# A change to a kernel

A Trainium2 kernel in raw Bass. Each change is traced through the code before it is run; then its result is given, and at the end why.

## The inputs

From the reference program:

~~~python
kernel_name = 'mk_flamingo_gated_d4_seqx_r8_6b1b33'
~~~

The reference program's inputs, by name, type and shape:

~~~text
x: float32 [4, 256, 256]
ctx_2048: float32 [4, 512, 256]
mask_BxS2_ik0: int32 [4, 512]
mask_BxS2_bk0: bool [4, 512]
g_xattn: float32 [4]
g_ffn: float32 [4]
L0_xattn_Wq: float32 [256, 256]
L0_xattn_bq: float32 [256]
L0_xattn_Wk: float32 [256, 256]
L0_xattn_bk: float32 [256]
L0_xattn_Wv: float32 [256, 256]
L0_xattn_bv: float32 [256]
L0_xattn_Wo: float32 [256, 256]
L0_xattn_bo: float32 [256]
L0_xattn_ln_gamma: float32 [256]
L0_xattn_ln_beta: float32 [256]
L0_xattn_residual_scale: float32 []
L0_ffn_gate_w: float32 [8, 256]
L0_ffn_w_gate: float32 [8, 256, 176]
L0_ffn_w_up: float32 [8, 256, 176]
L0_ffn_w_down: float32 [8, 176, 256]
L0_ffn_shgate_w: float32 [256]
L0_ffn_shw_gate: float32 [256, 352]
L0_ffn_shw_up: float32 [256, 352]
L0_ffn_shw_down: float32 [352, 256]
L1_ffn_router_w: float32 [256, 8]
L1_ffn_shared_gate: float32 [256, 256]
L1_ffn_shared_up: float32 [256, 256]
L1_ffn_shared_down: float32 [256, 256]
L1_ffn_w_gate: float32 [8, 256, 128]
L1_ffn_w_up: float32 [8, 256, 128]
L1_ffn_w_down: float32 [8, 128, 256]
L2_xattn_wq: float32 [256, 256]
L2_xattn_bq: float32 [256]
L2_xattn_wkv: float32 [512, 256]
L2_xattn_bkv: float32 [512]
L2_xattn_wp: float32 [256, 256]
L2_xattn_bp: float32 [256]
L2_ffn_up_weight: float32 [1024, 256]
L2_ffn_down_weight: float32 [256, 1024]
L2_ffn_up_scale: float32 [1024]
L2_ffn_down_scale: float32 [256]
L2_ffn_output_scale: float32 [1]
L3_xattn_context_lens: int32 [1]
L3_xattn_Wq: float32 [256, 256]
L3_xattn_bq: float32 [256]
L3_xattn_gq: float32 [256]
L3_xattn_Wk: float32 [256, 256]
L3_xattn_bk: float32 [256]
L3_xattn_gk: float32 [256]
L3_xattn_Wv: float32 [256, 256]
L3_xattn_bv: float32 [256]
L3_xattn_Wk_img: float32 [256, 256]
L3_xattn_bk_img: float32 [256]
L3_xattn_gk_img: float32 [256]
L3_xattn_Wv_img: float32 [256, 256]
L3_xattn_bv_img: float32 [256]
L3_xattn_Wo: float32 [256, 256]
L3_xattn_bo: float32 [256]
L3_ffn_gate_w: float32 [16, 256]
L3_ffn_w1: float32 [16, 352, 256]
L3_ffn_w2: float32 [16, 256, 176]
L3_ffn_shared_w1: float32 [704, 256]
L3_ffn_shared_w2: float32 [256, 352]
~~~

## The kernel

This version passes the check below. Parts that the changes do not touch are left out, as marked.

~~~python
from contextlib import ExitStack
import numpy as np
import concourse.bass as bass
from concourse import mybir
F32 = mybir.dt.float32
F32R = mybir.dt.float32r
I32 = mybir.dt.int32
U8 = mybir.dt.uint8
ACT = mybir.ActivationFunctionType
ALU = mybir.AluOpType
AX = mybir.AxisListType
P = 128
D = 256
KC = D // P
B = 4
S = 256
M = 512
T = B * S // P
QT = S // P
KT = M // P
NH = 16
HD = D // NH
NP = NH // 2
# ... lines 24 to 26 left out
HALF = 512
# ... lines 28 to 32 left out
LN_EPS = 1e-5
# ... lines 34 to 50 left out
def stage_steps(s, peak):
    a, r, d = s < B, peak and 1 <= s <= B, s >= 2
    plan = [(a, ("kv", s, 0)), (a, ("xt", s)), (r, ("neg", s - 1)), (a, ("kv", s, 1)), (a, ("kn", s, 0)),
            (r, ("re", s - 1, 0)), (a, ("st", s, 0)), (d, ("dt", s - 2, 0)), (r, ("re", s - 1, 1)),
            (a, ("tk", s, 0)), (d, ("dt", s - 2, 1)), (a, ("kn", s, 1)), (a, ("st", s, 1)), (a, ("q", s)),
# ... lines 56 to 65 stand in the diff
        steps.append(("sc", c, u))
        if u % 4 == 2 and u >= 4:
            steps.append(("wg", c, u // 4 - 1))
# ... lines 69 to 71 left out
def order(peak):
    steps = [("ln", 0)]
    for s in range(B + 2):
        stage = stage_steps(s, peak)
        if peak and s < B:
            stage += [("mx", s, h) for h in range(NH)]
# ... lines 78 to 84 left out
        for st in stage[lead:]:
# ... lines 86 to 92 left out
def uses(st):
    return [("k" if st[0] == "tk" else st[0], st[1], st[2], h) for h in range(2)]
def rings(blk, peak):
    turn, exchange = {}, {}
    for st in order(peak):
        if st[0] in ("tk", "tq", "re"):
# ... lines 99 to 101 left out
        elif st[0] == "dt":
            for part in range(2 if blk == 3 else 1):
                exchange[("dt", st[1], st[2], part)] = len(exchange)
        elif st[0] in ("xt", "ot", "wo"):
# ... lines 106 to 110 left out
def flamingo(nc, a, out):
    first = -(-nc.sbuf_base // 64) * 64
    top = [0]
    def at(name, offset, shape, dt=F32):
        return nc.alloc_sbuf_tensor_at(name, shape, dt, offset=first + offset)
# ... lines 116 to 125 left out
        return offset
    x = sb("x", [P, T, D])
    ctx_hi = sb("ctx_hi", [P, KC, B * M], F32R)
# ... lines 129 to 137 stand in the diff
    QREG = region(32768)
    qst = [at(f"queries{i}", QREG + i * 16384, [P, 2, NP, S], F32R) for i in range(2)]
    ff_s = at("ff_s", QREG, [P, 2, HALF])
# ... lines 141 to 148 left out
    probs = at("probs", PREG, [P, 3, 4, 2 * S])
# ... lines 150 to 152 left out
    pn = at("pn", KREG + 8192, [P, 2, M])
    pt_hi = at("pt_hi", KREG + 12288, [P, 2, KT, P], F32R)
    pt_lo = at("pt_lo", KREG + 16384, [P, 2, KT, P], F32R)
    ct_raw = at("ct_raw", PREG, [P, B, KC, M])
    bias_raw = at("bias_raw", PREG + 16384, [P, NB, D])
    w_hi = sb("w_hi", [P, 6, KC, D], F32R)
    WL = region(12288)
    w_lo = at("w_lo", WL, [P, 6, KC, D], F32R)
    w_raw = at("w_raw", WL, [P, 6, KC, D])
    w2_nat = at("w2_nat", WL + 4 * 2048, [P, 2, KC, D])
    w2_spread = at("w2_spread", WL, [P, 2, D])
    SREG = region(12288)
    stk = at("stack_k", SREG, [P, NH, 64], F32R)
    stq = at("stack_q", SREG + 4096, [P, 2, NH, 64], F32R)
    combine_t = at("combine_t", SREG, [P, B * S], F32R)
# ... lines 168 to 174 left out
    gate_raw = at("gate_raw", rt + 3008, [P, KC, 16])
    gate_hi = at("gate_hi", rt + 3136, [P, KC, 16], F32R)
    gate_lo = at("gate_lo", rt + 3264, [P, KC, 16], F32R)
    o_t = sb("o_t", [P, G, 2 * S])
# ... lines 179 to 182 left out
    xt_hi = sb("xt_hi", [P, KC, S], F32R)
    xt_lo = sb("xt_lo", [P, KC, S], F32R)
# ... lines 185 to 192 left out
    ident = ident_r[:, :].bitcast(F32)
    ident_raw = at("ident_raw", KREG, [P, P])
    w2_diag = at("w2_diag", KREG + 4096, [P, 4, P])
    negmax = sb("negmax", [P, 2, QT, NH, 2])
    g_all = sb("g_all", [P, 8])
    stat = sb("stat", [P, 8, 6])
    mv = sb("mv", [P, T, 2])
    ve = sb("ve", [P, T])
    rstd = sb("rstd", [P, T])
    half_neg = sb("half_neg", [P, T])
# ... lines 203 to 212 left out
    psum_cm = nc.psum_tensor("psum", [P, 8, 512], F32)
    ctx = ExitStack()
    psum = ctx.enter_context(psum_cm)
# ... lines 216 to 234 left out
        if (kind, blk) not in counted:
# ... lines 236 to 259 left out
    def link(eng, name, ins):
        chain[name] += 1
        ins.then_inc(sems[name], 1)
        eng.wait_ge(sems[name], chain[name])
    def then(ins, kind):
        ins.then_inc(sems[kind], 1)
    def passes(eng, dst, lhs, rhs, start=True, stop=True, groups=KC):
# ... lines 267 to 274 left out
    def attention(blk):
# ... lines 276 to 278 left out
        hi_steps = [e for e in sorted(exchange, key=exchange.get)
                    if e[0] == "xt" or e[0] == "ot"]
        two = blk == 3
        def w(eng, kind, n):
            if n > 0:
                eng.wait_ge(sems[kind], n + before_attention("pw" if kind[:2] == "pw" else kind, blk))
# ... lines 285 to 288 left out
        def place(b, i):
            bank = PROJ_BANKS[(5 * b + PROJ_USE[i]) % 3]
            half = D if i == 5 else 0
            return psum[:, bank, half:half + D]
        def full(b, i):
            return 5 * b + PROJ_USE[i] + 1
        def wait_proj_free(eng, b, i):
# ... lines 296 to 304 left out
            elif through_kn(pi):
# ... lines 306 to 313 left out
        def add_bias(eng, dst, mat, m=P, stop=True):
# ... lines 315 to 326 left out
        def stack_of(i):
            return stk[:, :, :] if i < 4 else stq[:, i - 4]
        def put_turned(eng, copy, u, src, kind):
            pairs, cols = slice(4 * u[3], 4 * u[3] + 4), slice(u[2] * P, (u[2] + 1) * P)
            src = src.rearrange("p (j c) -> p j c", c=P)
            if u[0] == "k":
                ins = copy(eng, kst[u[1] % 2][:, pairs, cols], src)
            else:
                for half in range(2):
# ... lines 336 to 342 stand in the diff
                    if (blk, mat) in BIAS:
                        last = add_bias(eng, dst[0:m], mat, m)
                return last
            def kv(b, kt):
                if b == 0 and kt == 0:
# ... lines 348 to 350 left out
                    elif blk == 2:
# ... lines 352 to 368 left out
            def xt(st):
                b = st[1]
                w(eng, "xn_done", b + 1)
                w(eng, "b_done", exchange[st])
                for c in range(KC):
                    for qt in range(QT):
                        last = eng.transpose(psum[:, 7, c * S + qt * P:c * S + (qt + 1) * P],
                                             xn[:, qt, c * P:(c + 1) * P], ident)
                then(last, "b_full")
            def q(b):
# ... lines 379 to 382 left out
                w(eng, "b_done", exchange[("xt", b)] + 1)
# ... lines 384 to 390 left out
            def turn_stacks(st):
                if st[0] == "tk":
                    w(eng, "kq_st", proj(st[1], st[2]) + 1)
                elif st[0] == "tq":
# ... lines 395 to 418 left out
            def ot(st):
# ... lines 420 to 427 left out
            def wo(st):
# ... lines 429 to 444 left out
            def scores(c, u):
                n = UNITS_OF_BATCH * c + u
                if u in (0, UNITS_OF_BATCH // 2):
                    wait_turned("re" if peak else "tq", c, u // 2)
# ... lines 449 to 451 left out
                for i in range(2):
                    kt = 2 * (part % 2) + i
                    last = eng.matmul(psum[:, n % 2, i * S:(i + 1) * S],
                                      kst[c % 2][:, h // 2, kt * P:(kt + 1) * P],
                                      qst[c % 2][:, h % 2, h // 2, :], start=True, stop=True,
                                      skip_group_check=True)
                then(last, "st_full")
            def maxima(b, h):
                if h == 0:
                    w(eng, "kn_done" if blk == 3 else "kq_st", 6 * (b + 1))
                if h in (0, NH // 2):
                    wait_turned("tq", b, h)
                for qt in range(QT):
                    n = QT * (NH * b + h) + qt
                    w(eng, "mx_done", n - 2)
                    last = eng.matmul(psum[:, PROJ_BANKS[n % 3], :],
                                      qst[b % 2][:, h % 2, h // 2, qt * P:(qt + 1) * P],
                                      kst[b % 2][:, h // 2, :], start=True, stop=True)
                    then(last, "mx_full")
            def weigh(c, part):
                g, half = divmod(part, 2)
                n = PARTS * c + part
                if half == 0:
# ... lines 475 to 479 left out
                if half == 0:
                    plan = [(0, 0, 0, True), (1, 1, 0, False)]
                elif two:
                    plan = [(2, 0, 0, False), (4, 0, S, False), (3, 1, S, False)]
                else:
                    plan = [(2, 0, 0, False), (3, 1, 0, False)]
                for at_, (slot, kt, col, first_) in enumerate(plan):
                    for j in range(4):
                        h = 4 * g + j
                        last = eng.matmul(psum[32 * j:32 * j + 32, 4, col:col + S],
                                          values[:, c % 2, slot, h * VW:h * VW + 32],
                                          probs[:, n % 3, j, kt * S:(kt + 1) * S],
                                          start=first_, stop=half == 1 and at_ == len(plan) - 1,
# ... lines 493 to 496 left out
            for st in steps:
                if st[0] == "kv":
                    kv(st[1], st[2])
                elif st[0] == "xt":
                    xt(st)
                elif st[0] == "q":
                    q(st[1])
                elif st[0] in ("tk", "tq", "re"):
# ... lines 505 to 510 stand in the diff
                    wo(st)
                elif st[0] == "sc":
                    scores(st[1], st[2])
                elif st[0] == "mx":
                    maxima(st[1], st[2])
                elif st[0] == "wg":
                    weigh(st[1], st[2])
        def act(eng):
            if two:
                for buf in range(2):
                    eng.activation(values[:, buf, 2, 0:NH * VW].rearrange("p (h c) -> p h c", c=VW)[:, :, HD],
# ... lines 522 to 543 left out
            def stack(b, i):
# ... lines 545 to 549 left out
                if i < 4:
# ... lines 551 to 553 left out
                    places = slice(0, 3, 2)
                else:
                    if b:
                        w(eng, "b_full", exchange[("re" if peak else "tq", b - 1, i - 4, 1)] + 1)
                    places = slice(0, 2)
# ... lines 559 to 568 left out
            def evacuate(c, g):
# ... lines 570 to 572 left out
                wd = 2 * S if two else S
                then(eng.activation(o_t[:, g, 0:wd], psum[:, 4, 0:wd], ACT.Copy), "o_done")
            for st in steps:
                if st[0] == "kv":
                    kv(st[1], st[2])
                elif st[0] == "q" and two:
                    for qt in range(QT):
                        square(st[1], 4 + qt)
                elif st[0] == "st":
                    stack(st[1], st[2])
                elif st[0] in ("tk", "tq", "re"):
# ... lines 584 to 587 left out
                elif st in hi_steps and blk != 2:
# ... lines 589 to 592 left out
                elif st[0] == "sc":
                    exponentials(st[1], st[2])
                elif st[0] == "ev":
                    evacuate(st[1], st[2])
        def pool_root(eng, n, src, dst, width, times=None):
            w(eng, "pw_in", n + 1)
            ins = eng.tensor_tensor(dst, src, half_neg[:, 0:width], ALU.pow)
            if times is not None:
# ... lines 601 to 610 stand in the diff
                    i = PROJ[st[2]]
                    pool_root(eng, n, rms[:, 1, i:i + 1], rms[:, 2, i:i + 1], 1, keep3[:, st[2]:st[2] + 1])
                    n += 1
                elif two and st[0] == "q":
                    for qt in range(QT):
                        i = PROJ[4 + qt]
                        pool_root(eng, n, rms[:, 1, i:i + 1], rms[:, 2, i:i + 1], 1)
                        n += 1
# ... lines 619 to 625 stand in the diff
                link(eng, "dve", ins)
            def ask_root(ins, key):
                then(ins, "pw_in")
                root_of[key] = roots[0]
                roots[0] += 1
            def quantize(src, qt, slot):
# ... lines 632 to 634 left out
                dl(eng.tensor_scalar(sc, sc, 1.0 / 127.0, 1e-8, ALU.mult, ALU.max))
                dl(eng.reciprocal(inv, sc))
                dl(eng.tensor_scalar(src, src, inv, MAGIC, ALU.mult, ALU.add))
                return eng.tensor_scalar(src, src, -MAGIC, 127.0, ALU.add, ALU.min)
            def ln(b):
# ... lines 640 to 643 left out
                for qt in range(QT):
                    last = eng.bn_stats(stat[:, qt, :], x[:, QT * b + qt, :])
                dl(last)
                for qt in range(QT):
                    last = eng.bn_aggr(mv[:, qt, :], stat[:, qt, :])
                dl(last)
                ask_root(eng.tensor_scalar(ve[:, 0:QT], mv[:, 0:QT, 1], LN_EPS, None, ALU.add), ("ln", b))
                w(eng, "pw_out", root_of[("ln", b)] + 1)
                for qt in range(QT):
                    ins = eng.tensor_scalar(xn[:, qt, :], x[:, QT * b + qt, :], mv[:, qt, 0:1],
                                            rstd[:, qt:qt + 1], ALU.subtract, ALU.mult)
# ... lines 655 to 658 left out
            def mean_square(n):
                w(eng, "ss_done", n + 1)
                ask_root(eng.tensor_scalar(rms[:, 1, n % 6:n % 6 + 1], rms[:, 0, n % 6:n % 6 + 1],
                                           1.0 / D, RMS_EPS, ALU.mult, ALU.add), n)
            def kn_step(b, i):
# ... lines 664 to 666 left out
                if two:
# ... lines 668 to 673 left out
                    ins = eng.scalar_tensor_tensor(dst, place(b, i), rms[:, 2, n % 6:n % 6 + 1],
                                                   rows[:, gain, :], ALU.mult, ALU.mult)
                else:
                    w(eng, "pj_full", full(b, i))
                    sc = 16 * (b % 2) + 2 * (i - 4)
                    dl(eng.scalar_tensor_tensor(dst, place(b, i), small[:, sc:sc + 1],
                                                w2_spread[:, 0, :], ALU.mult, ALU.mult))
                    ins = eng.tensor_tensor(dst, dst, rows[:, 0, :], ALU.add)
                then(ins, "kn_done")
            def stack(b, i):
# ... lines 684 to 693 left out
                if i < 4 and blk != 2:
                    cols = aug3[:, i, :] if two else aug0[:, KT * b + i:KT * b + i + 1]
# ... lines 696 to 706 left out
            def neg(b):
                w(eng, "mx_done", QT * NH * (b + 1))
                wd = 2 if two else 1
                for part in range(2):
                    for qt in range(QT):
                        st_ = stq[:, qt, :, 48:52].rearrange("p h (a two) -> p h a two", two=2)
# ... lines 713 to 716 left out
                        else:
                            ins = eng.tensor_tensor(dst, m, st_[:, :, 0:wd, 0].bitcast(F32), ALU.subtract)
# ... lines 719 to 722 left out
            def dt(b, qt):
                inv = small[:, 32:48]
                o = o_n[:, qt, :].rearrange("p (h c) -> p h c", c=HD)
                for part in range(2 if two else 1):
# ... lines 727 to 731 left out
                    if blk == 0:
                        again = small[:, 48:64]
                        dl(eng.tensor_tensor(again, total, inv, ALU.mult))
                        dl(eng.tensor_scalar(again, again, 1e-8, None, ALU.add))
                        dl(eng.reciprocal(again, again))
                        dl(eng.tensor_tensor(inv, inv, again, ALU.mult))
                    dst = o if part == 0 else o_tmp[:, :].rearrange("p (h c) -> p h c", c=HD)
                    spread = inv.rearrange("p (h one) -> p h one", one=1).to_broadcast([P, NH, HD])
                    then(eng.tensor_tensor(dst, got[:, :, 0:HD], spread, ALU.mult), "b_done")
                    w(eng, "b_done", e + 1)
                if two:
                    then(eng.tensor_tensor(o_n[:, qt, :], o_n[:, qt, :], o_tmp[:, :], ALU.add), "on_done")
                elif blk == 2:
                    then(quantize(o_n[:, qt, :], qt, 4 + 16 * (b % 2) + 2 * qt), "on_done")
            def exchange_lo(st):
# ... lines 747 to 752 left out
                else:
                    w(eng, "b_hi", hi_steps.index(st) + 1)
                    ins = eng.tensor_tensor(flat(lo), psum[:, 7, :], flat(hi).bitcast(F32), ALU.subtract)
                then(ins, "b_done")
            def wo(st):
# ... lines 758 to 760 left out
                if two:
                    for qt in range(QT):
                        xt_ = x[:, QT * b + qt, :]
# ... lines 764 to 769 stand in the diff
                    if blk == 0:
                        ins = eng.tensor_scalar(o_n[:, qt, :], src, res_scale, None, ALU.mult)
                    else:
                        sc = 4 + 16 * (b % 2) + 2 * qt
                        ins = eng.scalar_tensor_tensor(o_n[:, qt, :], src, small[:, sc:sc + 1],
                                                       w2_spread[:, 1, :], ALU.mult, ALU.mult)
                then(ins, "b_done")
                w(eng, "b_done", e + 1)
                if blk == 0:
                    eng.wait_ge(sems["d_rows0"], 32)
                    for qt in range(QT):
                        ins = eng.bn_stats(stat[:, 2 + qt, :], o_n[:, qt, :])
                    dl(ins)
                    for qt in range(QT):
                        ins = eng.bn_aggr(mv[:, 2 + qt, :], stat[:, 2 + qt, :])
                    dl(ins)
                    ask_root(eng.tensor_scalar(ve[:, 2:2 + QT], mv[:, 2:2 + QT, 1], LN_EPS, None, ALU.add),
                             ("wo", b))
                    w(eng, "pw_out", root_of[("wo", b)] + 1)
                    for qt in range(QT):
                        ins = eng.tensor_scalar(o_n[:, qt, :], o_n[:, qt, :], mv[:, 2 + qt, 0:1],
                                                rstd[:, 2 + qt:3 + qt], ALU.subtract, ALU.mult)
                    dl(ins)
                    for qt in range(QT):
                        ins = eng.tensor_tensor(o_n[:, qt, :], o_n[:, qt, :], rows[:, 0, :], ALU.mult)
                    dl(ins)
                for qt in range(QT):
                    ins = eng.tensor_tensor(o_n[:, qt, :], o_n[:, qt, :], rows[:, 1, :], ALU.add)
# ... lines 798 to 800 left out
                for qt in range(QT):
                    xt_ = x[:, QT * b + qt, :]
                    ins = eng.scalar_tensor_tensor(xt_, o_n[:, qt, :], tg, xt_, ALU.mult, ALU.add)
# ... lines 804 to 809 left out
            def maxima(b, h):
                for qt in range(QT):
# ... lines 812 to 815 left out
                    if two:
                        eng.tensor_reduce(dst[:, 0:1], bank[:, 0:IMG], AX.X, ALU.max, negate=True)
                        ins = eng.tensor_reduce(dst[:, 1:2], bank[:, IMG:M], AX.X, ALU.max, negate=True)
# ... lines 819 to 837 stand in the diff
                    for qt in range(QT):
                        mean_square(proj(st[1], 4 + qt))
                elif st[0] == "kn" and through_kn(st[2]):
                    kn_step(st[1], st[2])
                elif st[0] == "st":
                    stack(st[1], st[2])
                elif st[0] == "neg":
                    neg(st[1])
                elif st[0] in ("tk", "tq", "re"):
                    for use in uses(st)[1::2]:
                        w(eng, "b_full", exchange[use] + 1)
                        put_turned(eng, lambda e, dst, src: e.tensor_copy(dst, src), use, psum[:, 7, :],
                                   "b_done")
                elif st[0] in ("xt", "ot"):
                    exchange_lo(st)
                elif st[0] == "dt":
                    dt(st[1], st[2])
                elif st[0] == "wo":
                    wo(st)
                elif st[0] == "sc" and not peak and st[2] % 4 == 3:
                    clip(st[1], st[2] // 4)
                elif st[0] == "mx":
                    maxima(st[1], st[2])
        return pe, act, pool, dve
    def counts(f, kind):
# ... lines 863 to 867 left out
        if kind in ("f_xt", "f_hi", "f_lo"):
            return 4
        if kind in ("f_xn", "f_acc"):
            return T
        if kind in ("f_pin", "f_pout"):
# ... lines 873 to 881 left out
    def feed_forward(f):
# ... lines 883 to 891 left out
        def w(eng, kind, n):
            if isinstance(n, int) and before(kind) + n <= 0:
                return
            eng.wait_ge(sems[kind], n + before(kind))
# ... lines 896 to 905 left out
            return psum[:, t // 2, t % 2 * D:(t % 2 + 1) * D]
        def wcols(base, c0, slot):
            return lambda c: base[:, slot, c0 + c * P:c0 + (c + 1) * P]
# ... lines 909 to 914 stand in the diff
                lhs = [wcols(ff_wh, BG, slot)] + ([] if sign else [wcols(ff_wl, BG, slot)])
                then(passes(eng, psum[:, 4 + hf, :], lhs, tokens(hf)), "f_gf")
# ... lines 917 to 924 left out
            def down(n, tile, slot, hf):
# ... lines 926 to 932 left out
                for t in range(4):
                    cols = slice(t * P, (t + 1) * P)
                    last = passes(eng, acc(4 * hf + t), [lambda c: ff_hh[:, hf, cols],
                                                         lambda c: ff_hl[:, hf, cols]],
                                  rhs, start=False, stop=False, groups=1)
                then(last, "f_dd")
            def clear_sums():
# ... lines 940 to 953 stand in the diff
            w(eng, "f_lo", 4)
            if not sign:
                up(0, 0, 0)
                w(eng, "f_gl", 1)
                for t in range(T):
                    cols = slice(t * P, (t + 1) * P)
                    last = passes(eng, psum[:, 0, t * EL:(t + 1) * EL],
                                  [lambda c: ff_xh[:, c, cols], lambda c: ff_xl[:, c, cols]],
# ... lines 962 to 965 left out
                for t in range(T):
                    last = eng.transpose(psum[0:EC, 1 + t // 4, t % 4 * P:(t % 4 + 1) * P],
                                         rt_c[:, t, 0:EC], ident)
# ... lines 969 to 991 left out
        def act(eng):
# ... lines 993 to 1018 left out
            for i in range(4):
                w(eng, "f_xt", i + 1)
                hf, c = divmod(i, 2)
                then(eng.activation(ff_xh[:, c, hf * HALF:(hf + 1) * HALF], psum[:, 4 + i, :], ACT.Copy),
# ... lines 1023 to 1058 left out
            else:
                with eng.Fori(0, pairs - 1) as i:
                    step(i * 2 + 1, 1, i)
                    step(i * 2 + 2, 0, i + 1)
                step(tiles - 2, 1, pairs - 1)
# ... lines 1064 to 1073 stand in the diff
                return
            def lo(tile, slot):
                w(eng, "f_w1h", tile + 1)
                then(eng.tensor_tensor(ff_wl[:, slot, 0:2 * D], ff_raw[:, slot, 0:2 * D],
                                       ff_wh[:, slot, 0:2 * D].bitcast(F32), ALU.subtract), "f_w1r")
                w(eng, "f_w2h", tile + 1)
                then(eng.tensor_tensor(ff_wl[:, slot, 2 * D:3 * D], ff_raw[:, slot, BD:BD + D],
                                       ff_wh[:, slot, BD:BD + D].bitcast(F32), ALU.subtract), "f_w2r")
            lo(0, 0)
            if extra:
                extra()
            over_tiles(eng, lambda tile, slot, j: lo(tile, slot))
# ... lines 1086 to 1110 stand in the diff
                cols = slice(hf * HALF, (hf + 1) * HALF)
                then(eng.tensor_tensor(ff_xl[:, c, cols], psum[:, 4 + i, :], ff_xh[:, c, cols].bitcast(F32),
                                       ALU.subtract), "f_lo")
                if i == 1 and not sign:
                    w(eng, "f_gh", 1)
                    then(eng.tensor_tensor(gate_lo[:, :, :], gate_raw[:, :, :],
                                           gate_hi[:, :, :].bitcast(F32), ALU.subtract), "f_gl")
            def gated(n, hf):
                w(eng, "f_sd", n + 1)
                w(eng, "f_uf", n + 1)
                then(eng.tensor_tensor(ff_s[:, hf, :], ff_s[:, hf, :], psum[:, 6, :], ALU.mult), "f_td")
            def weighted(n, hf):
# ... lines 1123 to 1125 left out
                then(eng.tensor_tensor(ff_h[:, hf, :], ff_s[:, hf, :], psum[:, 7, :], ALU.mult), "f_hm")
            def relu(n, hf, tile, slot):
# ... lines 1128 to 1131 left out
                then(eng.tensor_scalar(ff_h[:, hf, :], psum[:, 4 + hf, :], fscale[:, slot:slot + 1], 0.0,
                                       ALU.mult, ALU.max), "f_hm")
            def half_lo(n, hf):
                w(eng, "f_hh", n + 1)
                then(eng.tensor_tensor(ff_hl[:, hf, :], ff_h[:, hf, :], ff_hh[:, hf, :].bitcast(F32),
                                       ALU.subtract), "f_hr")
            def route():
# ... lines 1139 to 1143 left out
                then(eng.tensor_tensor(p_, logits, spread(0), ALU.subtract), "f_re")
                w(eng, "f_ree", 1)
                dl(eng.tensor_reduce(rt_s[:, 1, :], p_, AX.X, ALU.add))
                dl(eng.reciprocal(rt_s[:, 2, :], rt_s[:, 1, :]))
                dl(eng.tensor_tensor(p_, p_, spread(2), ALU.mult))
# ... lines 1149 to 1156 left out
                ins = eng.tensor_tensor(rt_c[:, :, 0:E], p_, rt_o[:, :, 0:E], ALU.subtract)
                if f == 0:
                    dl(ins)
                    dl(eng.tensor_reduce(rt_s[:, 1, :], rt_c[:, :, 0:E], AX.X, ALU.add))
                    dl(eng.reciprocal(rt_s[:, 2, :], rt_s[:, 1, :]))
                    dl(eng.tensor_tensor(rt_c[:, :, 0:E], rt_c[:, :, 0:E], spread(2), ALU.mult))
                    dl(eng.tensor_scalar(rt_c[:, :, E], rt_c[:, :, E], 1.0, None, ALU.add))
                    ins = eng.reciprocal(rt_c[:, :, E], rt_c[:, :, E])
                then(ins, "f_cb")
                for i in range(2):
                    cols = slice(i * HALF, (i + 1) * HALF)
                    w(eng, "f_cth", i + 1)
                    then(eng.tensor_tensor(combine_t[32:32 + EC, cols], psum[0:EC, 1 + i, :],
                                           combine_t[0:EC, cols].bitcast(F32), ALU.subtract), "f_ctd")
            if sign:
                relu(0, 0, 0, 0)
                relu(1, 1, 0, 0)
                half_lo(0, 0)
            else:
# ... lines 1176 to 1178 left out
                gated(1, 1)
                half_lo(0, 0)
                weighted(1, 1)
# ... lines 1182 to 1193 stand in the diff
            for t in range(T):
                w(eng, "f_dd", N - 1 if t < 4 else N)
                xt_ = x[:, t, :]
                if sign:
                    dl(eng.tensor_tensor(o_n[:, t % 2, :], acc(t), rows[:, 2, :], ALU.mult))
                    ins = eng.scalar_tensor_tensor(xt_, o_n[:, t % 2, :], scal[:, 2:3], xt_, ALU.mult, ALU.add)
                else:
                    ins = eng.scalar_tensor_tensor(xt_, acc(t), g_all[:, 4 + f:5 + f], xt_, ALU.mult, ALU.add)
                then(ins, "f_acc")
            w(eng, "f_acc", T)
        def sp(eng, blocks):
# ... lines 1205 to 1212 left out
            pairs = (tiles - 2) // 2
            with eng.Fori(0, pairs) as i:
                load(i * 2 + 2, 0, i + 1)
# ... lines 1216 to 1222 stand in the diff
            wait(eng, "c_xn", b + 1)
            wait(eng, "c_lo", b)
            for c in range(KC):
                for qt in range(QT):
                    last = eng.transpose(psum[:, 3, c * S + qt * P:c * S + (qt + 1) * P],
                                         xn[:, qt, c * P:(c + 1) * P], ident)
# ... lines 1229 to 1242 left out
        def turn_p(i):
            wait(eng, "c_pn", i + 1)
            wait(eng, "c_tl", i - 1)
            for kt in range(KT):
                last = eng.transpose(psum[:, 6 + i % 2, kt * P:(kt + 1) * P],
                                     pn[:, i % 2, kt * P:(kt + 1) * P], ident)
# ... lines 1249 to 1261 left out
        for m in range(2):
            for c in range(KC):
                for r in range(2):
                    last = eng.transpose(psum[:, m, c * D + r * P:c * D + (r + 1) * P],
                                         w2_nat[:, m, r, c * P:(c + 1) * P], ident)
# ... lines 1267 to 1313 left out
    def memory_dve(eng):
        def dl(ins):
            link(eng, "dve", ins)
        def ln(b):
# ... lines 1318 to 1401 left out
    heads0, heads2, heads3 = attention(0), attention(2), attention(3)
    ff = [feed_forward(f) for f in range(4)]
# ... lines 1404 to 1408 left out
    def _(eng):
# ... lines 1410 to 1448 left out
        ff[0][4](eng, a["ff0"])
# ... lines 1450 to 1455 left out
        ff[1][4](eng, a["ff1"])
# ... lines 1457 to 1464 left out
        ff[2][4](eng, a["ff2"])
# ... lines 1466 to 1469 left out
        ff[3][4](eng, a["ff3"])
# ... lines 1471 to 1476 left out
    def _(eng):
        then(eng.memset(bias_raw[:, :, :], 0.0), "z_done")
        eng.memset(half_neg[:, :], -0.5)
        link(eng, "pool", eng.memset(values[:, :, :, :], 0.0))
        for buf in range(2):
            one = values[:, buf, 0:4, 0:NH * VW].rearrange("p s (h c) -> p s h c", c=VW)[:, :, :, HD]
            eng.memset(one, 1.0)
        eng.wait_ge(sems["d_small"], 16 * 7)
        for buf in range(2):
            mixed = values[:, buf, 4, 0:NH * VW].rearrange("p (h c) -> p h c", c=VW)[:, :, HD]
            ins = eng.tensor_copy(mixed, not_img[:, 2:3].to_broadcast([P, NH]))
        then(ins, "v_init")
        for b in range(1, B):
            eng.wait_ge(sems["ct_h"], b + 1)
# ... lines 1491 to 1497 stand in the diff
                link(eng, "pool", eng.tensor_copy(w_hi[:, m], w_raw[:, m]))
# ... lines 1499 to 1509 stand in the diff
        def w_part(m):
            eng.wait_ge(sems[f"d_w0{m}"], 16)
# ... lines 1512 to 1528 left out
        heads0[1](eng)
        ff[0][1](eng)
        memory_act(eng)
        ff[1][1](eng)
        heads2[1](eng)
        ff[2][1](eng)
        heads3[1](eng)
        ff[3][1](eng)
    @block.vector
    def _(eng):
        def w_part(n, m):
            eng.wait_ge(sems["w0_h"], n)
            then(eng.tensor_tensor(w_lo[:, m], w_raw[:, m], w_hi[:, m].bitcast(F32), ALU.subtract), "w0_l")
# ... lines 1542 to 1547 left out
        then(eng.tensor_tensor(ctx_lo[:, :, 0:M], ct_raw[:, 0], ctx_hi[:, :, 0:M].bitcast(F32), ALU.subtract),
             "ct_l0")
        eng.wait_ge(sems["bias_h"], 1)
        for r in (32, 96):
            then(eng.tensor_tensor(bias[r:r + 1], bias_raw[r:r + 1], bias[r:r + 1].bitcast(F32),
                                   ALU.subtract), "bias_l")
# ... lines 1554 to 1557 left out
        link(eng, "dve", eng.tensor_scalar(aug0[:, :], mask_i[:, :], 0.5, 1.0, ALU.is_gt, ALU.subtract))
        link(eng, "dve", eng.tensor_scalar(aug0[:, :], aug0[:, :], -FAR, None, ALU.mult))
        lens, none = small[:, 0:1], small[:, 1:2]
        link(eng, "dve", eng.tensor_copy(lens, lens_i[:, :]))
        link(eng, "dve", eng.tensor_scalar(none, lens, 0.5, None, ALU.is_lt))
        keep = small[:, 4:8]
        link(eng, "dve", eng.tensor_scalar(keep, text_at, lens, none, ALU.is_lt, ALU.max))
        link(eng, "dve", eng.tensor_scalar(keep, keep, 1.0, -FAR, ALU.subtract, ALU.mult))
# ... lines 1566 to 1569 left out
        link(eng, "dve", eng.tensor_scalar(keep3[:, :], not_img, none, None, ALU.mult))
        then(eng.tensor_scalar(keep3[:, :], keep3[:, :], -1.0, 1.0, ALU.mult, ALU.add), "aug_done")
        eng.wait_ge(sems["aug_done"], 1)
        eng.wait_ge(sems["g_tanh"], 1)
# ... lines 1574 to 1601 stand in the diff
    import concourse.bacc as bacc
    from concourse.bass_utils import run_bass_kernel_spmd
    v = {name: np.ascontiguousarray(value) for name, value in inputs.items()}
    def chunks(m):
        return m.reshape(KC, P, -1).transpose(1, 0, 2)
    def tiles_of(f, gate, up, down):
# ... lines 1608 to 1614 left out
        for t in range(n):
            cols = slice(t * P, (t + 1) * P)
            out[t, :, BG:BG + D] = chunks(gate[:, cols]).reshape(P, D)
            out[t, :, BU:BU + D] = chunks(up[:, cols]).reshape(P, D)
            out[t, :, BD:BD + D] = down[cols]
            select = (owner[None, cols] == np.arange(32)[:, None]).astype(np.float32)
# ... lines 1621 to 1626 left out
    arrays["x"] = v["x"].reshape(B * S, D)
# ... lines 1628 to 1640 left out
    arrays["ident"] = np.eye(P, dtype=np.float32)
# ... lines 1642 to 1685 left out
~~~

## The check

Each version is built for the chip and then run in the instruction-level simulator with its race detector on. The run must end, and the outputs must be finite and agree with the reference within bounds. A version can fail by a data race, a semaphore race, a deadlock, NaN or inf, wrong values, a read of memory that it has not written, or a refusal by the build. The simulator fills memory that was never written with NaN and refuses most reads of bytes that still belong to an earlier tile.

## Change 1, to the kernel above

~~~diff
--- before.py
+++ after.py
@@ -56,10 +56,11 @@
             (a, ("kn", s, 4)), (a, ("kn", s, 5)), (a, ("tk", s, 1)), (a, ("st", s, 4)), (a, ("st", s, 5)),
             (a, ("kv", s, 2)), (a, ("tq", s, 0)), (a, ("kn", s, 2)), (d, ("ot", s - 2)), (a, ("st", s, 2)),
             (a, ("tq", s, 1)), (a, ("kv", s, 3)), (a, ("tk", s, 2)), (d, ("wo", s - 2)), (a, ("kn", s, 3)),
-            (a, ("st", s, 3)), (s + 1 < B, ("ln", s + 1)), (a, ("tk", s, 3))]
+            (a, ("st", s, 3)), (s + 1 < B, ("ln", s + 1)), (a, ("tk", s, 3)),
+            (s == B, ("early",))]
     return [st for there, st in plan if there]
 COST = {"kv": 2.0, "xt": 0.8, "neg": 0.5, "re": 1.8, "kn": 0.3, "st": 0.6, "tk": 1.7, "q": 1.5, "dt": 1.0,
-        "ot": 0.8, "tq": 1.8, "ln": 0.8, "wo": 1.2, "mx": 1.25}
+        "ot": 0.8, "tq": 1.8, "ln": 0.8, "wo": 1.2, "mx": 1.25, "early": 4.0}
 def head_steps(c):
     steps = []
     for u in range(UNITS_OF_BATCH):
@@ -129,9 +130,9 @@
     ctx_lo = sb("ctx_lo", [P, KC, B * M], F32R)
     KREG = region(32768)
     kst = [at(f"keys{i}", KREG + i * 16384, [P, NP, M], F32R) for i in range(2)]
-    ff_xh = at("ff_xh", KREG, [P, KC, B * S], F32R)
-    ff_xl = at("ff_xl", KREG + 8192, [P, KC, B * S], F32R)
-    ff_xn = at("ff_xn", KREG + 16384, [P, T, D])
+    ff_xn = at("ff_xn", KREG, [P, T, D])
+    ff_xh = at("ff_xh", KREG + 8192, [P, KC, B * S], F32R)
+    ff_xl = at("ff_xl", KREG + 16384, [P, KC, B * S], F32R)
     cn_raw = at("cn_raw", KREG + 24576, [P, 2, KT, D])
     mask_u8 = at("mask_u8", KREG, [P, B, M], U8)
     mask_row = at("mask_row", KREG + 2048, [P, M], F32R)
@@ -336,7 +337,7 @@
                     rows_ = slice(64 * half, 64 * half + 64)
                     ins = copy(eng, qst[u[1] % 2][rows_, half, pairs, cols], src[rows_])
             then(ins, kind)
-        def pe(eng):
+        def pe(eng, early):
             def project(mats, dst, mm_lhs):
                 for mat, m in mats:
                     last = passes(eng, dst[0:m], mm_lhs(m), parts(mat), stop=False)
@@ -505,6 +506,8 @@
                     turn_stacks(st)
                 elif st[0] == "dt":
                     dt(st[1], st[2])
+                    if st[1:] == (B - 1, QT - 1):
+                        early(eng)
                 elif st[0] == "ot":
                     ot(st)
                 elif st[0] == "wo":
@@ -601,10 +604,12 @@
                 link(eng, "pool", ins)
                 ins = eng.tensor_tensor(dst, dst, times, ALU.mult)
             then(ins, "pw_out")
-        def pool(eng):
+        def pool(eng, early):
             n = 0
             for st in steps:
-                if st[0] == "ln":
+                if st[0] == "early":
+                    early(eng)
+                elif st[0] == "ln":
                     pool_root(eng, n, ve[:, 0:QT], rstd[:, 0:QT], QT)
                     n += 1
                 elif two and st[0] == "kv":
@@ -619,7 +624,7 @@
                 elif blk == 0 and st[0] == "wo":
                     pool_root(eng, n, ve[:, 2:2 + QT], rstd[:, 2:2 + QT], QT)
                     n += 1
-        def dve(eng):
+        def dve(eng, early):
             roots = [0]
             root_of = {}
             def dl(ins):
@@ -764,6 +769,7 @@
                         ins = eng.scalar_tensor_tensor(xt_, psum[:, 7, qt * S:(qt + 1) * S], tg, xt_,
                                                        ALU.mult, ALU.add)
                     then(ins, "b_done")
+                    w(eng, "b_done", e + 1)
                     return
                 for qt in range(QT):
                     src = psum[:, 7, qt * S:(qt + 1) * S]
@@ -819,19 +825,24 @@
                     else:
                         ins = eng.tensor_reduce(dst[:, 0:1], bank, AX.X, ALU.max, negate=True)
                     then(ins, "mx_done")
-            eng.memset(stk[:, :, 48:64].bitcast(F32), 0.0)
-            dl(eng.memset(stq[:, :, :, 48:64].bitcast(F32), 0.0))
-            if blk == 2:
-                eng.memset(stk[:, :, 48:50].bitcast(F32), 1.0)
-            dl(eng.memset(stq[:, :, :, 52:53].bitcast(F32), 1.0))
-            for half in range(2):
-                for buf in range(2):
-                    r = 64 * (1 - half)
-                    ins = eng.memset(qst[buf][r:r + 64, half].bitcast(F32), 0.0)
-            dl(ins)
+            def prepare():
+                eng.memset(stk[:, :, 48:64].bitcast(F32), 0.0)
+                dl(eng.memset(stq[:, :, :, 48:64].bitcast(F32), 0.0))
+                if blk == 2:
+                    eng.memset(stk[:, :, 48:50].bitcast(F32), 1.0)
+                dl(eng.memset(stq[:, :, :, 52:53].bitcast(F32), 1.0))
+                for half in range(2):
+                    for buf in range(2):
+                        r = 64 * (1 - half)
+                        ins = eng.memset(qst[buf][r:r + 64, half].bitcast(F32), 0.0)
+                dl(ins)
             for st in steps:
                 if st[0] == "ln":
                     ln(st[1])
+                    if st[1] == 0:
+                        prepare()
+                elif st[0] == "early":
+                    early(eng)
                 elif st[0] == "kv" and two:
                     mean_square(proj(st[1], st[2]))
                 elif st[0] == "q" and two:
@@ -909,6 +920,35 @@
         def tokens(hf):
             return [lambda c: ff_xh[:, c, hf * HALF:(hf + 1) * HALF],
                     lambda c: ff_xl[:, c, hf * HALF:(hf + 1) * HALF]]
+        FIRST = (0, 6, T)
+        def turn_tokens(eng, hf):
+            for c in range(KC):
+                for t in range(4):
+                    if c == 0:
+                        w(eng, "f_xn", 4 * hf + t + 1)
+                    last = eng.transpose(psum[:, 4 + 2 * hf + c, t * P:(t + 1) * P],
+                                         ff_xn[:, 4 * hf + t, c * P:(c + 1) * P], ident)
+                then(last, "f_xt")
+        def roots(eng, i):
+            w(eng, "f_pin", i + 1)
+            tiles_ = slice(FIRST[i], FIRST[i + 1])
+            then(eng.tensor_tensor(rstd[:, tiles_], ve[:, tiles_], half_neg[:, tiles_], ALU.pow), "f_pout")
+        def normalize(eng, i):
+            tiles_ = range(FIRST[i], FIRST[i + 1])
+            for t in tiles_:
+                last = eng.bn_stats(stat[:, t, :], x[:, t, :])
+            link(eng, "dve", last)
+            for t in tiles_:
+                last = eng.bn_aggr(mv[:, t, :], stat[:, t, :])
+            link(eng, "dve", last)
+            cols = slice(FIRST[i], FIRST[i + 1])
+            then(eng.tensor_scalar(ve[:, cols], mv[:, cols, 1], LN_EPS, None, ALU.add), "f_pin")
+            w(eng, "f_pout", i + 1)
+            for t in tiles_:
+                then(eng.tensor_scalar(ff_xn[:, t, :], x[:, t, :], mv[:, t, 0:1], rstd[:, t:t + 1],
+                                       ALU.subtract, ALU.mult), "f_xn")
+            w(eng, "f_xn", FIRST[i + 1])
+        early = (lambda eng: turn_tokens(eng, 0), lambda eng: roots(eng, 0), lambda eng: normalize(eng, 0))
         def pe(eng):
             def gate(n, slot, hf):
                 w(eng, "f_hm" if sign else "f_sd", n - 1)
@@ -940,14 +980,7 @@
                 for bank in range(4):
                     eng.matmul(psum[:, bank, :], zeros, ff_xh[:, 0, 0:HALF], start=True, stop=False,
                                skip_group_check=True)
-            for hf in range(2):
-                for c in range(KC):
-                    for t in range(4):
-                        if c == 0:
-                            w(eng, "f_xn", 4 * hf + t + 1)
-                        last = eng.transpose(psum[:, 4 + 2 * hf + c, t * P:(t + 1) * P],
-                                             ff_xn[:, 4 * hf + t, c * P:(c + 1) * P], ident)
-                    then(last, "f_xt")
+            turn_tokens(eng, 1)
             w(eng, "f_lo", 2)
             w(eng, "f_w1h" if sign else "f_w1r", 1)
             gate(0, 0, 0)
@@ -1064,10 +1097,7 @@
                 step(tiles - 1, 0, pairs, more=False)
             half_hi(N - 1, 1)
         def pool(eng, extra=None):
-            for i in range(2):
-                w(eng, "f_pin", i + 1)
-                then(eng.tensor_tensor(rstd[:, 4 * i:4 * i + 4], ve[:, 4 * i:4 * i + 4], half_neg[:, 0:4],
-                                       ALU.pow), "f_pout")
+            roots(eng, 1)
             if sign:
                 if extra:
                     extra()
@@ -1086,25 +1116,12 @@
         def dve(eng):
             def dl(ins):
                 link(eng, "dve", ins)
+            normalize(eng, 1)
             if not sign:
                 eng.memset(combine_t[0:64, :].bitcast(F32), 0.0)
                 eng.memset(rt_w[:, :, E:24], -1.0)
                 if f:
                     eng.memset(rt_c[:, :, E:E + 1], 1.0)
-            for i in range(2):
-                for t in range(4 * i, 4 * i + 4):
-                    last = eng.bn_stats(stat[:, t, :], x[:, t, :])
-                dl(last)
-                for t in range(4 * i, 4 * i + 4):
-                    last = eng.bn_aggr(mv[:, t, :], stat[:, t, :])
-                dl(last)
-                then(eng.tensor_scalar(ve[:, 4 * i:4 * i + 4], mv[:, 4 * i:4 * i + 4, 1], LN_EPS, None,
-                                       ALU.add), "f_pin")
-            for i in range(2):
-                w(eng, "f_pout", i + 1)
-                for t in range(4 * i, 4 * i + 4):
-                    then(eng.tensor_scalar(ff_xn[:, t, :], x[:, t, :], mv[:, t, 0:1], rstd[:, t:t + 1],
-                                           ALU.subtract, ALU.mult), "f_xn")
             for i in range(4):
                 w(eng, "f_hi", i + 1)
                 hf, c = divmod(i, 2)
@@ -1182,12 +1199,11 @@
             def step(tile, slot, j):
                 for hf in range(2):
                     n = tile * 2 + hf
+                    half_lo(n - 1, 1 - hf)
                     if sign:
                         relu(n, hf, tile, slot)
-                        half_lo(n - 1, 1 - hf)
                     else:
                         gated(n, hf)
-                        half_lo(n - 1, 1 - hf)
                         weighted(n, hf)
             over_tiles(eng, step)
             half_lo(N - 1, 1)
@@ -1216,7 +1232,7 @@
                 load(i * 2 + 3, 1, i + 1)
             if tiles % 2:
                 load(tiles - 1, 0, tiles // 2)
-        return pe, act, pool, dve, sp
+        return pe, act, pool, dve, sp, early
     def memory_pe(eng):
         eng.wait_ge(sems["f_acc"], T)
         def turn_x(b):
@@ -1491,7 +1507,7 @@
             cols = slice(b * M, (b + 1) * M)
             then(eng.tensor_tensor(ctx_lo[:, :, cols], ct_raw[:, b], ctx_hi[:, :, cols].bitcast(F32),
                                    ALU.subtract), "ct_l")
-        heads0[2](eng)
+        heads0[2](eng, ff[0][5][1])
         def split(mats, ready, done):
             for i, m in enumerate(mats):
                 ready(i, m)
@@ -1499,11 +1515,12 @@
                 then(eng.tensor_tensor(w_lo[:, m], w_raw[:, m], w_hi[:, m].bitcast(F32), ALU.subtract), done)
         ff[0][2](eng, extra=lambda: split((WK, WV), lambda i, m: eng.wait_ge(sems["d_w2"], 32), "w2_l"))
         memory_pool(eng)
+        ff[1][5][1](eng)
         ff[1][2](eng)
-        heads2[2](eng)
+        heads2[2](eng, ff[2][5][1])
         ff[2][2](eng, extra=lambda: split((WK, WKI, WV, WVI, WQ, WO),
                                           lambda i, m: eng.wait_ge(sems[f"d_w3{m}"], 16), "w3_l"))
-        heads3[2](eng)
+        heads3[2](eng, ff[3][5][1])
         ff[3][2](eng)
     @block.scalar
     def _(eng):
@@ -1574,28 +1591,30 @@
         link(eng, "dve", eng.tensor_scalar(scal[:, 0:1], scal[:, 0:1], 0.0, 0.3, ALU.max, ALU.min))
         link(eng, "dve", eng.tensor_tensor(scal[:, 2:3], scal[:, 1:2], g_all[:, 6:7], ALU.mult))
         eng.wait_ge(sems["d_x0"], 16)
-        heads0[3](eng)
+        heads0[3](eng, ff[0][5][2])
         ff[0][3](eng)
         memory_dve(eng)
+        ff[1][5][2](eng)
         ff[1][3](eng)
         eng.wait_ge(sems["d_rows2"], 32)
-        heads2[3](eng)
+        heads2[3](eng, ff[2][5][2])
         eng.wait_ge(sems["d_down"], 16)
         ff[2][3](eng)
         eng.wait_ge(sems["d_rows3"], 64)
-        heads3[3](eng)
+        heads3[3](eng, ff[3][5][2])
         ff[3][3](eng)
     @block.tensor
     def _(eng):
         eng.wait_ge(sems["d_small"], 16 * 7)
         eng.wait_ge(sems["ones_done"], 3)
-        heads0[0](eng)
+        heads0[0](eng, ff[0][5][0])
         ff[0][0](eng)
         memory_pe(eng)
+        ff[1][5][0](eng)
         ff[1][0](eng)
-        heads2[0](eng)
+        heads2[0](eng, ff[2][5][0])
         ff[2][0](eng)
-        heads3[0](eng)
+        heads3[0](eng, ff[3][5][0])
         ff[3][0](eng)
     ctx.close()
 def kernel(**inputs):
~~~

### Trace

1. Hunks in order.
 - `stage_steps`: a step `("early",)` at the end of stage s == B; COST 4.0.
 - SBUF: `ff_xn` moves to KREG+0, `ff_xh` to +8192, `ff_xl` to +16384.
 - `pe`, `pool`, `dve` of attention take `early`. PE calls it after dt(3,1); pool and DVE call it at the new step.
 - `wo` with `two` gets a `b_done` wait.
 - The DVE memsets of stk, stq and qst become `prepare()`, run after ln(0).
 - Feed-forward: `FIRST = (0, 6, T)`, `turn_tokens`, `roots`, `normalize`, on `f_pin`, `f_pout`, `f_xn`, `f_xt`, banks 4 to 7, stat, mv, ve, rstd. The old loops are removed.
 - DVE `step`: `half_lo(n - 1)` now precedes `relu` or `gated`.
 - The tuple grows to six entries, and the calls pass `[5][k]`; ff 1 calls its early parts after memory.

2. Does the step reach the engines consistently? At s = 4 the plan holds the steps of batch 3 (neg, re when peak) and dt, ot, wo of batch 2, then early. Stage 5 holds dt(3,·), ot(3), wo(3). DVE and pool walk the same `steps`. The printed ACT and PE chains test `st[0]` and fall through for "early". `rings` tests `st[0]` first as well. `st[1:] == (B - 1, QT - 1)` is (3, 1), met once, on a dt step.

3. Are x tiles 0..5 final at early? wo(2) writes `x[:, QT * b + qt, :]`, tiles 4 and 5, and precedes early. Tiles 6 and 7 are written by wo(3), and `FIRST[1]` = 6 leaves them to `normalize(eng, 1)`. The split fits.

4. Is the x write complete when `bn_stats` reads it? The Trainium skill (VectorE) states that DRAIN does not make a same-engine read-after-write safe. With `two`, the added `w(eng, "b_done", e + 1)` follows the increment on the x write. In blocks 0 and 2 the last printed line is `ins = eng.scalar_tensor_tensor(xt_, o_n..., xt_, ...)`, and the next lines (804 to 809) are left out. Whether a link stands there is not visible. Each dependent stage above in that branch ends with a `dl` or a wait where lines are printed. This stays the weakest point, without a printed failure.

5. Semaphore counts. `f_pin`: one increment per normalize, two per f, as before. `f_pout`: two. `f_xn`: 6 + 2 = 8 = T, matching `counts`. `f_xt`: two banks per half, 2 + 2 = 4, matching `return 4`. Each is incremented by a single engine. PE for hf 0 waits for 1..4; for hf 1 it waits for 5..8.

6. Is there a cycle? DVE early waits for `f_pout` 1; pool needs only earlier `pw_in` roots, all asked for before early on DVE, then `f_pin` 1. PE waits for `f_xn` 4 after dt(3,1), and DVE raises it before its own dt(3,0). DVE never needs ot(3) or wo(3) before early. The chain closes without a loop.

7. Small statistics buffers. Early writes stat, mv, ve and rstd columns 0..5. wo(3) in block 0 later overwrites columns 2 and 3. `w(eng, "f_xn", FIRST[i + 1])` waits for all six reads of mv and rstd first. Pool wrote rstd 2:4 for wo(2), and DVE waited for that `pw_out`. ln(3) lies earlier, in stage 2, so columns 0 and 1 are free. `half_neg` is [P, 8], so slices 0:6 and 6:8 are in bounds, on SBUF for GpSimd.

8. Does early `ff_xn` hit live keys? Tiles 0..5 take 6 × 1024 = 6144 bytes at KREG, inside keys0 (0..16383), used by batches 0 and 2. Batch 3 uses keys1, at +16384. wo(2) on DVE follows PE's wo(2), which follows the weighing and scores of batch 2. In the old layout `ff_xn` sat in keys1, which batch 3 still reads; the swap avoids that. `ff_xh` and `ff_xl` are written only after PE's token transposes, which follow all scores on a queue that completes in order.

9. PSUM banks. Early PE writes banks 4 and 5. Bank 4 holds the output sums; dt(3,·) consumes `o_t`, which ACT fills from bank 4 and signals with `o_done`. The dt wait is left out, but dt cannot be right without that copy. The projection banks' last readers signal `kq_st` or `mx_done`, needed by tk, tq and neg of batch 3. The hf 1 transposes can enter bank 6 once `f_xn` is 5, which may be before DVE finishes wo(3); that read is in bank 7. Bank 7 waits for c == 1, hence for `f_xn` 8, which DVE raises after wo(3). No collision follows.

10. `prepare()` after ln(0). It writes stk and stq columns 48:64 and the off-diagonal halves of qst. ACT's `places` `slice(0, 3, 2)` and `slice(0, 2)` point to other 16-column groups; `put_turned` writes rows 64*half, while the memsets write 64*(1-half). DVE's first `st` comes later and the last memset is linked. PE's first turn waits for `kq_st`.

11. ff 1. `normalize(eng, 0)` comes straight after memory_dve. `w2_diag` at KREG+4096..6143 now lies under `ff_xn`, where formerly `ff_xh` lay. Could PE still read it? Its use is left out; memory's last x updates on DVE consume later PE work, so its reads end earlier if the spread belongs to memory. memory_dve's last x write covers batch 3, while normalize(0) reads tiles 0..5 and links before tiles 6 and 7 are read.

12. combine_t, rt_w and rt_c memsets move after normalize(1). Their readers are in route or on PE after it, behind `f_hi` and several `dl` links, so the wait is still present.

13. Reordered `half_lo`. At n = 2: `half_lo(1, 1)` waits for `f_hh` 2, from ACT on ff_h[1], ready since `f_hm` 2. It needs nothing from gated(2) or relu(2). In the old order, half_lo(n-2) read ff_h[hf] directly before relu(n) overwrote it; now half_lo(n-1) and, from n = 3 on, relu(n-1) lie between. In the middle trip, n = 7, the same holds. At the end half_lo(N-1, 1) follows relu(N-1). ACT's step body is left out, but no printed ACT product needs `f_td`.

14. Do SP's reloads key on `f_xt` or `f_xn`, which now rise before wo(3)? Those lines are left out. Pool's `split` still follows `roots(eng, 1)`, whose `f_pin` comes after wo(3), so w_hi is safe on printed lines.

15. Weighing: no printed fault appears. The riskiest new access is DVE's early write of `ff_xn` over keys0, closed by wo(2) preceding it and by batch 3 using keys1. The residual doubt is x's read-after-write in blocks 0 and 2, and the unseen triggers. The forecast is a pass.

Verdict before the run: it passes the check (chance of passing: 70 in 100).

### Result

The version passed the check.

## Why change 1 passed

A near version failed with a data race:

~~~text
RaceCondition: Single-core race (core 0)
READ(x_49) without proper synchronization with prior op WRITE(x_49) which is DVE instruction #1642, but this READ is only synchronized with DVE instructions through #1641.
Prior Instruction I-5748 : DVE TensorScalarPtr wait:S[b_full]>=150 out=[dt.float32@x_49_set+1024:[[2048, 128], [1, 256]]] in=[dt.float32@psum_set+3584:[[4096, 128], [1, 256]], dt.float32@g_all_110_set+3:[[8, 128], [1, 1]], dt.float32@x_49_set+1024:[[2048, 128], [1, 256]]] op0=AluOpType.mult reverse0=False op1=AluOpType.add reverse1=False apply_transpose=False is_tensor_scalar_addr=False is_scalar_tensor_tensor=True is_tensor_tensor_scan=False negate_second_output=False 
[cut]
~~~

From that version to this one:

~~~diff
--- before.py
+++ after.py
@@ -770,4 +770,5 @@
                                                        ALU.mult, ALU.add)
                     then(ins, "b_done")
+                    w(eng, "b_done", e + 1)
                     return
                 for qt in range(QT):
~~~

The change moves the feed-forward's first `bn_stats` over `x` to the `early` step, which `stage_steps` lists directly after `wo(2)` among the steps it plans. In the `two` branch, `wo` writes `x[:, QT * b + qt, :]` and raises `b_done`. The added `w(eng, "b_done", e + 1)` then makes DVE wait for its own write before `normalize` reads tiles 0 to 5.

The near version lacks only that line. Its message names the write: `x_49_set+1024` is 4 × 256, so tile 4, batch 2 and `qt` 0. `psum_set+3584` is bank 7, and `g_all_110_set+3` is the gate of block 3. The read was ordered only through #1641, one short of #1642. The reader is cut off; it is likely the `bn_stats` of tile 4.

The rule comes from the message, and the Trainium skill's VectorE page agrees: the DRAIN makes no same-engine read-after-write safe.

In the kernel before the change the line was absent too. There, tiles 4 to 7 were read only after the `dl(last)` that closed the first half's `bn_stats`. That wait also covered the earlier `wo` writes on DVE.

The trace in hindsight. The forecast was right. Step 4 decided it: it asks whether the write of `x` is complete when `bn_stats` reads it, and closes block 3 with the added wait. The near version's message confirms that question. Step 15 ranks `ff_xn` over keys0 as the riskiest access and keeps the read-after-write as residual doubt, though step 4 had called it the weakest point. Steps 4 (blocks 0 and 2), 9, 11, 13 and 14 rest partly on left-out lines. The pass settles these doubts for the checker; chip behaviour was not run.

To carry over. When a read is moved forward to stand directly behind a write on the same VectorE queue, check that a wait on the increment of that write or of a later VectorE compute instruction, or an explicit drain, lies between them, and do so in each branch of the writer, early returns included.
